# A change to a kernel

A Trainium2 kernel in raw Bass. Each change is traced through the code before it is run; then its result is given, and at the end why.

## The inputs

From the reference program:

~~~python
kernel_name = 'mk_macaron_d2_jaxref_r8_0972d0'
~~~

The reference program's inputs, by name, type and shape:

~~~text
L0_attn_u: float32 [1, 2048, 512]
L0_attn_Lambda_ri: float32 [64, 2]
L0_attn_p_ri: float32 [64, 2]
L0_attn_q_ri: float32 [64, 2]
L0_attn_Vc_ri: float32 [64, 64, 2]
L0_attn_Ct_ri: float32 [1, 64, 2]
L0_attn_Bp: float32 [64, 1]
L0_attn_D: float32 [1]
L0_attn_log_step: float32 [1]
L0_ffn_qweight: int32 [512, 384]
L0_ffn_weight_scale: float32 [512, 1]
L0_ffn_weight_zero_point: float32 [512, 1]
L0_ffn_bias: float32 [512]
L1_attn_Lambda_ri: float32 [64, 2]
L1_attn_p_ri: float32 [64, 2]
L1_attn_q_ri: float32 [64, 2]
L1_attn_Vc_ri: float32 [64, 64, 2]
L1_attn_Ct_ri: float32 [1, 64, 2]
L1_attn_Bp: float32 [64, 1]
L1_attn_D: float32 [1]
L1_attn_log_step: float32 [1]
L1_ffn_W_gate: float32 [1376, 512]
L1_ffn_W_up: float32 [1376, 512]
L1_ffn_W_down: float32 [512, 1376]
~~~

## The kernel

This version passes the check below. Parts that the changes do not touch are left out, as marked.

~~~python
from contextlib import ExitStack
from dataclasses import dataclass
import numpy as np
import concourse.bass as bass
from concourse import mybir
F32 = mybir.dt.float32
F32R = mybir.dt.float32r
I32 = mybir.dt.int32
ALU = mybir.AluOpType
ACT = mybir.ActivationFunctionType
AX = mybir.AxisListType
P = 128
ROWS = 2048
D = 512
F = 1376
NS = 64
EPS = 1e-5
TILES = ROWS // P
KT = D // P
FT = (F + P - 1) // P
CONST_COLUMNS = 5
BLK = 4
STATS_AHEAD, RSTD_AHEAD, NORM_AHEAD, XT_AHEAD, BIAS_AHEAD = 7, 6, 5, 4, 1
LN_SLOTS = 8
SECOND_AT = TILES + 2
XT_SLOTS = 4
EMB_SLOTS = 2
UNITS = 4
UTILES = 8
STEPS = UNITS * FT
PASSES = 2 * FT
WD_RING = 3
HALF_D = D // 2
S4, A22, A11, A12, S2, S1, S3 = range(7)
A21_RAW = S4
RAW_BLOCKS = 4
FIRST_OPERANDS, LAST_OPERANDS = (A11, S3 + 1), (S4, A22 + 1)
B11, B21, B22, T1, T2, T3, T4N = range(7)
M1, M2, M6, M5, M7, M4, M3 = range(1, 8)
C11, U2, T_SUM, U3, C22, C21, C12 = range(1, 8)
READS = 7
HALF = KT // 2
(LAM_R, LAM_I, P_R, P_I, Q_R, Q_I, CT_R, CT_I, LOGSTEP, D_0, D_1) = range(11)
VC0 = 12
BP0 = VC0 + 2 * NS
IDENT, CAUSAL, TWIST_C1, TWIST_S, TWIST_C2 = 0, P, 2 * P, 4 * P, 6 * P
NPLUS = 8 * P
FOLD = NPLUS + 2 * KT
TABCOLS = FOLD + HALF
PARCOLS = BP0 + NS
@dataclass(frozen=True)
class Item:
    kind: str
    layer: int
    tile: int
    number: int
    x_from: tuple
def unit_tile(u, half, r):
    return UTILES * (u % 2) + 2 * r + half
def plan_items():
    items, last, counts = [], {}, {"light": 0, "prep": 0}
    def light(kind, layer, tile):
        n = counts["light"]
        items.append(Item(kind, layer, tile, n, last.get(tile, ("load", 0))))
        last[tile] = ("light", n + 1)
        counts["light"] = n + 1
    def prep(tile):
        items.append(Item("prep", 0, tile, counts["prep"], last[tile]))
        counts["prep"] += 1
    def ffn(u):
        for half in range(2):
            for r in range(BLK):
                last[unit_tile(u, half, r)] = ("ffn", UTILES * u + BLK * half + r + 1)
    for t in range(TILES):
        light("quant", 0, t)
    for t in range(TILES):
        light("conv", 0, t)
    after = {UTILES - 1 + p: (p,) for p in range(UTILES)}
    for t in range(TILES):
        light("quant", 0, t)
        for p in after.get(t, ()):
            prep(p)
    before_units = len(items)
    starts = {0: before_units}
    for t in range(UTILES, TILES):
        prep(t)
    ffn(0)
    starts[1] = len(items)
    for t in range(UTILES):
        light("conv", 1, t)
    for t in range(UTILES):
        prep(t)
    ffn(1)
    starts[2] = len(items)
    for t in range(UTILES, TILES):
        light("conv", 1, t)
    for t in range(UTILES, TILES):
        prep(t)
    starts[3] = len(items)
    return items, before_units, starts
ITEMS, PRE, UNIT_ITEMS = plan_items()
LIGHTS_BEFORE_UNITS = 3 * TILES
EMBEDDED = {0: 0, 1: UTILES, 2: UTILES, 3: 0}
STATS_OF_STEP = {u: {f: [] for f in range(FT)} for u in range(UNITS)}
for _u in range(UNITS - 1):
    for _e in range(EMBEDDED[_u]):
        STATS_OF_STEP[_u][_e].append(UNIT_ITEMS[_u] + _e)
    for _p in range(UTILES):
        _f = 7 + _p // 2 if EMBEDDED[_u] else 1 + _p
        STATS_OF_STEP[_u][_f].append(UNIT_ITEMS[_u] + EMBEDDED[_u] + _p)
PAIR_BEFORE_PASS = {-1: 0, 1: 1, 3: 2, 5: 3}
def pair_items(pair):
    u, s = pair // BLK, pair % BLK
    if u == 0:
        return [n for n in range(PRE) if ITEMS[n].kind == "prep" and ITEMS[n].number // 2 == pair]
    n = UNIT_ITEMS[u - 1] + EMBEDDED[u - 1] + 2 * s
    return [n, n + 1]
def is_light(n):
    return ITEMS[n].kind != "prep"
def tp_bank(n):
    if n < PRE:
        return n % 4
    if is_light(n):
        return 2
    s, i = (ITEMS[n].number % UTILES) // 2, ITEMS[n].number % 2
    return (2 if s % 2 == 0 else 0) + i
def embedded_item(u, e):
    return UNIT_ITEMS[u] + e
def build(nc, x_in, params, qweight, qshift, qrows, qbias, wgu, wdown, cos_in, sin_in, omega_in, table_in, out):
    with ExitStack() as ctx:
        cursor = [(nc.sbuf_base + 255) // 256 * 256]
        def overlay(name, shape, dt, at):
            return nc.alloc_sbuf_tensor_at(name, shape, dt, offset=at)
        def nbytes(shape):
            return (int(np.prod(shape[1:])) * 4 + 31) // 32 * 32
        def sb(name, shape, dt):
            at = cursor[0]
            cursor[0] += nbytes(shape)
            return overlay(name, shape, dt, at), at
        def sem(name):
            return ctx.enter_context(nc.semaphore(name))
        X, _ = sb("x_rows", [P, TILES, D], F32)
# ... lines 143 to 154 left out
        GU, _ = sb("gate_up", [P, 3, D], F32)
        TMP1, tmp1_at = sb("pair_work", [P, 3, D], F32)
        LN, _ = sb("normalised", [P, LN_SLOTS, D], F32)
# ... lines 158 to 165 left out
        silu_warm, _ = sb("silu_of_a_constant", [P, 1], F32)
        assert cursor[0] <= nc.sbuf_usable_end, (cursor[0], nc.sbuf_usable_end)
        Wr = overlay("raw_weights", [P, 2, 2, 7, 2 * P], F32, w_at)
        WDr = overlay("raw_down", [P, WD_RING, 2, D], F32, wd_at)
        saved_w = nc.dram_tensor("saved_weights", (FT, P, 2, 7, 2 * P), F32).ap()
        saved_wd = nc.dram_tensor("saved_down", (FT, P, 2, D), F32).ap()
        m1, u2, u3 = SNAP[:, 0, :], SNAP[:, 1, :], SNAP[:, 2, :]
        g0, u1, g1 = GU[:, 0, :], GU[:, 1, :], GU[:, 2, :]
        XF = [overlay(f"pair_first_{i}", [P, 2, P], F32, at) for i, at in enumerate((snap_at, tmp1_at))]
        XG = [overlay(f"pair_second_{i}", [P, 2, P], F32, at + 1024) for i, at in enumerate((snap_at, tmp1_at))]
        TS = [overlay(f"pair_sums_{i}", [P, 4, 2, P], F32, at + 2048) for i, at in enumerate((snap_at, tmp1_at))]
        XTh = overlay("xt_hi", [P, KT, XT_SLOTS, P], F32R, r_at)
        XTl = overlay("xt_lo", [P, KT, XT_SLOTS, P], F32R, r_at + 4 * KT * XT_SLOTS * P)
        Qh = overlay("dequant_hi", [P, KT, D], F32R, h1_at)
        Ql = overlay("dequant_lo", [P, KT, D], F32R, h1_at + 4 * KT * D)
# ... lines 181 to 183 left out
        TOEh, TOEl = (TOE0h, TOE1h), (TOE0l, TOE1l)
        assert 8 * KT * D + 12 * D <= FT * D * 4
        sc = [op_at]
        def scratch(name, shape, dt=F32):
            t = overlay(name, shape, dt, sc[0])
            sc[0] += nbytes(shape)
            return t
# ... lines 191 to 222 left out
        toe = scratch("toeplitz_f32", [P, 2, D])
        assert sc[0] <= w_at + 4 * 7 * 2 * P
        ONES, HALVES = 0, 1
        front = [ctx.enter_context(nc.psum_tensor(f"front{i}", [P, D], F32)) for i in range(4)]
        acc = [ctx.enter_context(nc.psum_tensor(f"acc{i}", [P, D], F32)) for i in range(BLK)]
        def sum_of(k, product):
            return front[(7 * k + product) % 2]
# ... lines 230 to 240 left out
        x_first_in = [sem("x_in_tiles_0_1"), sem("x_in_tiles_2_3")]
        x_in_sem = {g: sem(f"x_in_{g}") for g in range(1, TILES // BLK)}
        setup_dve = sem("setup_dve")
        setup_pool = sem("setup_pool")
# ... lines 245 to 284 left out
        wd_saved = [sem(f"wd_saved_{i}") for i in range(WD_RING)]
        wd_in = [sem(f"wd_in_{i}") for i in range(WD_RING)]
        w_step = sem("weight_sums")
        w_hi = sem("weight_hi")
        w_ready = sem("weight_ready")
        wd_hi = sem("down_weight_hi")
        wd_ready = sem("down_weight_ready")
        m_ready = sem("product_ready")
        snap_done = sem("snapshot_done")
        front_read = sem("front_read")
        silu_done = sem("silu_done")
        first_made = sem("first_hidden_made")
        h1_made = sem("second_hidden_made")
        hid_hi = sem("hidden_hi_done")
        hid_ready = sem("hidden_ready")
        pass_done = sem("down_pass_done")
        down_ready = sem("down_ready")
        pair_copied = sem("pair_copied")
        pair_hi = sem("pair_hi")
        pair_step = sem("pair_sums_made")
        pair_lo = sem("pair_lo")
        sums_hi = sem("pair_sums_hi")
        sums_lo = sem("pair_sums_lo")
        block = ctx.enter_context(nc.Block())
        x_v = x_in.rearrange("o (t p) d -> p (o t) d", p=P)
        out_v = out.rearrange("o (t p) d -> p (o t) d", p=P)
        LOADS_OF_X = {**{t: x_first_in[t // 2] for t in range(BLK)}, **{t: x_in_sem[t // BLK] for t in range(BLK, TILES)}}
        QUANTS_BEFORE = {0: 0, 2: TILES}
        def x_tile(t):
            return X[:, t:t + 1, :].rearrange("p o d -> p (o d)")
        def wait_rows(eng, n):
            source, count = ITEMS[n].x_from
            if source == "load":
                eng.wait_ge(LOADS_OF_X[ITEMS[n].tile], 16)
            elif source == "light":
                eng.wait_ge(light_updated, count)
            else:
                eng.wait_ge(ffn_updated, count)
        def wait_pass(eng, q):
            if q % FT == FT - 1:
                eng.wait_ge(down_ready, (q // FT + 1) * BLK)
            else:
                eng.wait_ge(pass_done, q // FT * (FT - 1) + q % FT + 1)
        def xt_buffers(n):
            l = ITEMS[n].number
            if n < PRE:
                return XTh[:, :, l % XT_SLOTS, :], XTl[:, :, l % XT_SLOTS, :], XT_SLOTS
            return XEh[:, :, l % EMB_SLOTS, :], XEl[:, :, l % EMB_SLOTS, :], EMB_SLOTS
        def sum_bank(n):
            l = ITEMS[n].number
            if n >= PRE:
                return front[3]
            return acc[l % 2] if l < TILES else acc[(l + 1) % (BLK - 1)]
        def quant_number(n):
            l = ITEMS[n].number
            return l if l < TILES else l - TILES
        def stats_step(dve, n):
            wait_rows(dve, n)
            if n >= LN_SLOTS:
                dve.wait_ge(norm_done, n - LN_SLOTS + 1)
            nc.vector.bn_stats(bnst[:, n % LN_SLOTS, :], x_tile(ITEMS[n].tile)).then_inc(stats_raw, 1)
        def aggregate_step(dve, n):
            dve.wait_ge(stats_raw, n + 1)
            nc.vector.bn_aggr(mv[:, n % LN_SLOTS, :], bnst[:, n % LN_SLOTS, :]).then_inc(stats_ready, 1)
        def rstd_step(pool, n):
            slot = n % LN_SLOTS
            pool.wait_ge(stats_ready, n + 1)
            nc.gpsimd.tensor_tensor(minus_mean[:, slot, :], mv[:, slot, 0:1], consts[:, 2:3], ALU.mult
                                    ).then_inc(mean_negated, 1)
            nc.gpsimd.tensor_tensor(veps[:, slot, :], mv[:, slot, 1:2], consts[:, 0:1], ALU.add).then_inc(eps_added, 1)
            pool.wait_ge(eps_added, n + 1)
            nc.gpsimd.tensor_tensor(rstd[:, slot, :], veps[:, slot, :], consts[:, 1:2], ALU.pow).then_inc(rstd_made, 1)
            pool.wait_ge(rstd_made, n + 1)
            pool.wait_ge(mean_negated, n + 1)
            nc.gpsimd.tensor_tensor(nmr[:, slot, :], minus_mean[:, slot, :], rstd[:, slot, :], ALU.mult
                                    ).then_inc(rstd_ready, 1)
        def norm_step(act, n):
            slot = n % LN_SLOTS
            if n >= LN_SLOTS:
                act.wait_ge(transposed, n - LN_SLOTS + 1)
            act.wait_ge(rstd_ready, n + 1)
            nc.scalar.activation(LN[:, slot, :], x_tile(ITEMS[n].tile), ACT.Identity, bias=nmr[:, slot, :],
                                 scale=rstd[:, slot, :]).then_inc(norm_done, 1)
        def transpose_step(pe, n):
            pe.wait_ge(norm_done, n + 1)
            o = front[tp_bank(n)]
            for j in range(KT):
                last = nc.tensor.transpose(o[:, j * P:(j + 1) * P], LN[:, n % LN_SLOTS, j * P:(j + 1) * P], ident[:])
            last.then_inc(transposed, 1)
        def bank(n):
            return front[tp_bank(n)][:, :].rearrange("p (j r) -> p j r", j=KT)
        def xt_hi_step(act, n):
            hi, _, slots = xt_buffers(n)
            l = ITEMS[n].number
            if l >= slots:
                act.wait_ge(acc_ready, l - slots + 1)
            act.wait_ge(transposed, n + 1)
            nc.scalar.activation(hi, bank(n), ACT.Copy).then_inc(xt_hi_done, 1)
        def xt_lo_step(dve, n):
            hi, lo, _ = xt_buffers(n)
            dve.wait_ge(xt_hi_done, ITEMS[n].number + 1)
            nc.vector.tensor_tensor(lo, bank(n), hi.bitcast(F32), ALU.subtract).then_inc(xt_ready, 1)
        def update_step(dve, n):
            dve.wait_ge(acc_ready, ITEMS[n].number + 1)
            xt = x_tile(ITEMS[n].tile)
            nc.vector.tensor_tensor(xt, sum_bank(n)[:], xt, ALU.add).then_inc(light_updated, 1)
        def operand(t, first, last, s):
            return t[:, first:last, :, s * P:(s + 1) * P]
        def pair_copies(act, pair):
# ... lines 394 to 396 left out
            if pair >= 2:
                act.wait_ge(pair_step, 4 * (pair - 1))
            if pair >= BLK and s == 0:
                act.wait_ge(front_read, READS * FT * (pair // BLK))
            nc.scalar.activation(XF[w][:], bank(a)[:, 0:2, :], ACT.Copy).then_inc(pair_copied, 1)
# ... lines 402 to 421 left out
        def pair_lows(dve, pair):
            s = pair % BLK
            a, b = pair_items(pair)
            nc.vector.tensor_tensor(operand(OPl, B11, B21 + 1, s), bank(a).rearrange("p (h j) r -> p h j r", h=2),
                                    operand(OPh, B11, B21 + 1, s).bitcast(F32), ALU.subtract).then_inc(pair_lo, 1)
            nc.vector.tensor_tensor(operand(OPl, B22, B22 + 1, s), bank(b)[:, 2:4, :].unsqueeze(1),
                                    operand(OPh, B22, B22 + 1, s).bitcast(F32), ALU.subtract).then_inc(pair_lo, 1)
        def sums_hi_step(act, pair):
            act.wait_ge(pair_step, 4 * pair + 4)
            nc.scalar.activation(operand(OPh, T1, T4N + 1, pair % BLK), TS[pair % 2][:], ACT.Copy).then_inc(sums_hi, 1)
        def sums_lo_step(pool, pair, which):
            s, w = pair % BLK, pair % 2
            pool.wait_ge(sums_hi, pair + 1)
            for i in which:
                nc.gpsimd.tensor_tensor(operand(OPl, T1 + i, T1 + i + 1, s), TS[w][:, i:i + 1, :, :],
                                        operand(OPh, T1 + i, T1 + i + 1, s).bitcast(F32), ALU.subtract
                                        ).then_inc(sums_lo, 1)
        def wait_pair_banks(eng, pair):
            eng.wait_ge(pair_lo, 2 * pair + 2)
        def second_of_pair(n):
            return n < PRE and ITEMS[n].kind == "prep" and ITEMS[n].number % 2 == 1
        HI, LO = 0, 1
        def flat(t, k, part, first, last):
            return t[:, k % 2, part, first:last, :].rearrange("p o c -> p (o c)")
        def weight_hi(act, k, first, last):
            if first == A22:
                act.wait_ge(w_in[k % 2], 16 * (k // 2 + 1))
            else:
                act.wait_ge(w_step, 4 * k + 4)
            nc.scalar.activation(flat(W, k, HI, first, last), flat(Wr, k, LO, first, last), ACT.Copy).then_inc(w_hi, 1)
        def weight_hi_raw(act, k):
            weight_hi(act, k, A22, A12 + 1)
        def weight_hi_sums(act, k):
            weight_hi(act, k, S2, S3 + 1)
            weight_hi(act, k, S4, S4 + 1)
        def raw_block(k, i):
            return flat(Wr, k, LO, i, i + 1)
        def weight_sums_a(dve, k):
            dve.wait_ge(w_in[k % 2], 16 * (k // 2 + 1))
            nc.vector.tensor_tensor(raw_block(k, S1), raw_block(k, A21_RAW), raw_block(k, A22), ALU.add).then_inc(w_step, 1)
            nc.vector.tensor_tensor(raw_block(k, S3), raw_block(k, A11), raw_block(k, A21_RAW), ALU.subtract
                                    ).then_inc(w_step, 1)
        def weight_sums_b(dve, k):
            dve.wait_ge(w_step, 4 * k + 2)
            nc.vector.tensor_tensor(raw_block(k, S2), raw_block(k, S1), raw_block(k, A11), ALU.subtract
                                    ).then_inc(w_step, 1)
            dve.wait_ge(w_step, 4 * k + 3)
            nc.vector.tensor_tensor(raw_block(k, S4), raw_block(k, A12), raw_block(k, S2), ALU.subtract
                                    ).then_inc(w_step, 1)
        def weight_lows(dve, k):
            dve.wait_ge(w_step, 4 * k + 4)
            for i, (first, last) in enumerate(((A22, A12 + 1), (S2, S3 + 1), (S4, S4 + 1))):
                dve.wait_ge(w_hi, 3 * k + i + 1)
                nc.vector.tensor_tensor(flat(W, k, LO, first, last), flat(Wr, k, LO, first, last),
                                        flat(W, k, HI, first, last).bitcast(F32), ALU.subtract).then_inc(w_ready, 1)
        def down_weight_hi(act, q):
            act.wait_ge(wd_in[q % WD_RING], 16 * (q // WD_RING + 1))
            nc.scalar.activation(WD[:, q % WD_RING, HI, :], WDr[:, q % WD_RING, LO, :], ACT.Copy).then_inc(wd_hi, 1)
        def down_weight_lo(pool, q):
            pool.wait_ge(wd_hi, q + 1)
            nc.gpsimd.tensor_tensor(WD[:, q % WD_RING, LO, :], WDr[:, q % WD_RING, LO, :],
                                    WD[:, q % WD_RING, HI, :].bitcast(F32), ALU.subtract).then_inc(wd_ready, 1)
        @block.sync
        def _(sp):
            sp.dma_start(par[:], params).then_inc(params_in, 16)
            def load_first_x(h):
                two = slice(2 * h, 2 * h + 2)
                sp.dma_start(X[:, two, :], x_v[:, two, :]).then_inc(x_first_in[h], 16)
            def load_quantised(j):
                sp.dma_start(qraw[:, j, :], qweight[:, j, :]).then_inc(quant_in[j], 16)
# ... lines 492 to 507 left out
            def load_raw(k):
                if k >= 2:
                    sp.wait_ge(m_ready, 7 * (k - 1))
                    sp.wait_ge(w_saved[k % 2], 16 * (k // 2))
                sp.dma_start(Wr[:, k % 2, LO, 0:RAW_BLOCKS, :].rearrange("p o c -> p (o c)"), wgu[:, k, :]
                             ).then_inc(w_in[k % 2], 16)
            def save_weights(k):
                sp.wait_ge(w_ready, 3 * (k + 1))
                sp.dma_start(saved_w[k].rearrange("p h o c -> p (h o c)"),
                             W[:, k % 2].rearrange("p h o c -> p (h o c)").bitcast(F32)).then_inc(w_saved[k % 2], 16)
            def load_raw_down(q):
                if q >= WD_RING:
                    wait_pass(sp, q - WD_RING)
                    sp.wait_ge(wd_saved[q % WD_RING], 16 * (q // WD_RING))
                sp.dma_start(WDr[:, q % WD_RING, LO, :], wdown[:, q, :]).then_inc(wd_in[q % WD_RING], 16)
            def save_down(q):
                sp.wait_ge(wd_ready, q + 1)
                sp.dma_start(saved_wd[q].rearrange("p h c -> p (h c)"),
                             WD[:, q % WD_RING].rearrange("p h c -> p (h c)").bitcast(F32)).then_inc(wd_saved[q % WD_RING], 16)
            def store(u, half, r0, r1):
                sp.wait_ge(ffn_updated, UTILES * u + BLK * half + r1)
                tiles = slice(unit_tile(u, half, r0), unit_tile(u, half, r1 - 1) + 1, 2)
                sp.dma_start(out_v[:, tiles, :], X[:, tiles, :]).then_inc(stored, 16)
# ... lines 531 to 555 left out
        def _(pool):
            TT = nc.gpsimd.tensor_tensor
            values = (EPS, -0.5, -1.0, float(np.e), 2.0)
            for i, value in enumerate(values):
                nc.gpsimd.memset(consts[:, i:i + 1], value).then_inc(const_ready, 1)
            nc.gpsimd.memset(rhs1[:], 0.0).then_inc(const_ready, 1)
            nc.gpsimd.memset(rhs2[:], 0.0).then_inc(const_ready, 1)
            assert len(values) == CONST_COLUMNS
            for i, value in enumerate((1.0, 0.5)):
                nc.gpsimd.memset(spread[:, i, :], value).then_inc(spread_ready, 1)
            pool.wait_ge(const_ready, CONST_COLUMNS + 2)
            minus, euler, two = consts[:, 2:3], consts[:, 3:4], consts[:, 4:5]
            chain = [0]
            def link(ins):
                chain[0] += 1
                ins.then_inc(setup_pool, 1)
                pool.wait_ge(setup_pool, chain[0])
            def col(c):
                return par[:, c:c + 1]
# ... lines 575 to 583 left out
            def dequant_lo(j):
                pool.wait_ge(dequant_hi, j + 1)
                TT(Ql[:, j, :], wq[:, j, :], Qh[:, j, :].bitcast(F32), ALU.subtract).then_inc(dequant_split, 1)
# ... lines 587 to 592 left out
            dequant_lo(2)
            for n in range(XT_SLOTS, RSTD_AHEAD):
                rstd_step(pool, n)
            def bias_step(n):
                pool.wait_ge(norm_done, n + 1)
                nc.gpsimd.tensor_tensor(x_tile(ITEMS[n].tile), x_tile(ITEMS[n].tile), biasB[:], ALU.add
                                        ).then_inc(bias_added, 1)
            NUMERATORS_AT = 1
            def numerators():
                pool.wait_ge(b_ready, 1)
                for a, (ur, ui) in enumerate(((CT_R, CT_I), (Q_R, Q_I))):
                    wide = lambda c: col(c).to_broadcast([P, 2])
                    TT(part[:, 0, :], vec[:, 0, :], wide(ur), ALU.mult)
# ... lines 606 to 609 left out
                    link(TT(num_i[:, a, :], part[:, 2, :], part[:, 3, :], ALU.subtract))
                pool.wait_ge(rstd_ready, NUMERATORS_AT + RSTD_AHEAD + 1)
                for layer in range(2):
                    rows = slice(layer * NS, layer * NS + NS)
# ... lines 614 to 621 left out
            def invert(c):
                cols = slice(c * P, (c + 1) * P)
                pool.wait_ge(den_recip, c + 1)
                TT(Rr[:, cols], den_r[:, cols], tmp[:, cols], ALU.mult).then_inc(inv_den_ready, 1)
                TT(Ri[:, cols], den_i[:, cols], tmp[:, cols], ALU.mult).then_inc(inv_den_ready, 1)
            pool.wait_ge(bias_ready, 1)
            for n in range(BIAS_AHEAD):
                bias_step(n)
            for n in range(PRE):
                if n + RSTD_AHEAD < PRE:
                    rstd_step(pool, n + RSTD_AHEAD)
                if n + BIAS_AHEAD < PRE and ITEMS[n + BIAS_AHEAD].kind == "quant":
                    bias_step(n + BIAS_AHEAD)
                if n == NUMERATORS_AT:
                    numerators()
# ... lines 637 to 641 left out
                for later, which in ((3, (0, 1)), (2, (2, 3))):
                    if n + later < PRE and second_of_pair(n + later):
                        sums_lo_step(pool, ITEMS[n + later].number // 2, which)
                if n == PRE - 3:
                    down_weight_lo(pool, 0)
            def load_split(k, operands, product, arrived):
                if k >= STEPS:
                    return
                f, o = k % FT, slice(*operands)
                pool.wait_ge(m_ready, 7 * (k - 2) + product)
                if k - 2 < FT:
                    pool.wait_ge(w_saved[k % 2], 16 * ((k - 2) // 2 + 1))
                if k < 2 * FT:
                    pool.wait_ge(w_saved[f % 2], 16 * (f // 2 + 1))
                nc.gpsimd.dma_start(W[:, k % 2, :, o, :].rearrange("p h o c -> p h (o c)"),
                                 saved_w[f][:, :, o, :].rearrange("p h o c -> p h (o c)")).then_inc(arrived[k % 2], 16)
            def load_down(q):
                if q >= UNITS * PASSES:
                    return
                f = q % FT
                wait_pass(pool, q - WD_RING)
                if q - WD_RING < FT:
                    pool.wait_ge(wd_saved[q % WD_RING], 16 * ((q - WD_RING) // WD_RING + 1))
                if q < 2 * FT:
                    pool.wait_ge(wd_saved[f % WD_RING], 16 * (f // WD_RING + 1))
                nc.gpsimd.dma_start(WD[:, q % WD_RING].rearrange("p h c -> p (h c)"),
                                    saved_wd[f].rearrange("p h c -> p (h c)")).then_inc(wd_split_in[q % WD_RING], 16)
            def second_hidden(k):
                f, u = k % FT, k // FT
                pool.wait_ge(silu_done, 2 * k + 2)
                pool.wait_ge(front_read, READS * k + C22)
                if u:
                    pool.wait_ge(hid_ready, PASSES * (u - 1) + FT + f + 1)
                TT(H1[:, f, :], g1, u1, ALU.mult).then_inc(h1_made, 1)
            for u in range(UNITS):
                for f in range(FT):
                    k, q = FT * u + f, PASSES * u + f
                    if f:
                        second_hidden(k - 1)
                    for n in STATS_OF_STEP[u].get(f - 1, ()):
                        rstd_step(pool, n)
                    if q + 1 < FT:
# ... lines 684 to 693 left out
                for j in range(-1, FT - 1):
                    load_down(PASSES * u + FT + j + WD_RING)
                    if u + 1 < UNITS and 1 <= j <= 2 * BLK:
                        sums_lo_step(pool, BLK * (u + 1) + (j - 1) // 2, (0, 1) if j % 2 else (2, 3))
        @block.scalar
        def _(act):
            def den_scale():
                act.wait_ge(coef_ready, 1)
                act.wait_ge(omega_in_sem, 16)
                nc.scalar.activation(den_r[:], om[:, 0, :], ACT.Copy, scale=small[:, 1:2]).then_inc(den_scaled, 1)
                nc.scalar.activation(den_i[:], om[:, 2, :], ACT.Copy, scale=small[:, 8:9]).then_inc(den_scaled, 1)
            def den_square():
                act.wait_ge(den_ready, 2)
                nc.scalar.activation(mag[:], den_r[:], ACT.Square).then_inc(den_squared, 1)
                nc.scalar.activation(tmp[:], den_i[:], ACT.Square).then_inc(den_squared, 1)
            def toe_round(layer):
                act.wait_ge(toe_ready, layer + 1)
                nc.scalar.activation(TOEh[layer][:], toe[:, layer, :], ACT.Copy).then_inc(toe_hi, 1)
            def dequant_round(j):
                act.wait_ge(dequant_ready, j + 1)
                nc.scalar.activation(Qh[:, j, :], wq[:, j, :], ACT.Copy).then_inc(dequant_hi, 1)
            act.wait_ge(const_ready, CONST_COLUMNS + 2)
            nc.scalar.activation(silu_warm[:], consts[:, 0:1], ACT.Silu)
            act.wait_ge(rows_spread, 3)
            nc.scalar.activation(biasB[:], acc[1][:], ACT.Copy).then_inc(bias_ready, 1)
            norm_step(act, 0)
            norm_step(act, 1)
            for j in range(KT):
                dequant_round(j)
                xt_hi_step(act, j)
                if j < 2:
                    norm_step(act, j + 2)
            norm_step(act, XT_SLOTS)
            den_scale()
            for n in range(PRE):
                m = n + XT_AHEAD
                if m < PRE and is_light(m):
                    xt_hi_step(act, m)
                elif m < PRE and second_of_pair(m):
                    pair_copies(act, ITEMS[m].number // 2)
                if n + NORM_AHEAD < PRE:
                    norm_step(act, n + NORM_AHEAD)
                if n + 3 < PRE and second_of_pair(n + 3):
                    sums_hi_step(act, ITEMS[n + 3].number // 2)
                if n == 1:
                    den_square()
                if n in (13, SECOND_AT + 6):
                    toe_round(0 if n == 13 else 1)
                if n == PRE - 6:
                    weight_hi_raw(act, 0)
                if n == PRE - 4:
                    weight_hi_sums(act, 0)
                    down_weight_hi(act, 0)
            def snapshot(k):
                act.wait_ge(m_ready, 7 * k + M1)
                nc.scalar.activation(m1, sum_of(k, M1)[:], ACT.Copy).then_inc(snap_done, 1)
            def silu(k, t, read):
                act.wait_ge(front_read, READS * k + read)
                nc.scalar.activation(t, t, ACT.Silu).then_inc(silu_done, 1)
            def hidden_hi(q, src):
                if q >= 2:
                    wait_pass(act, q - 2)
                nc.scalar.activation(Hh[:, q % 2, :], src, ACT.Copy).then_inc(hid_hi, 1)
            def second_hidden_hi(u, j):
                act.wait_ge(h1_made, FT * u + j + 1)
                hidden_hi(PASSES * u + FT + j, H1[:, j, :])
            for u in range(UNITS):
                for f in range(FT):
# ... lines 762 to 766 left out
                    if k + 1 < FT:
                        weight_hi_raw(act, k + 1)
                    for n in STATS_OF_STEP[u].get(f - 1, ()):
                        norm_step(act, n)
                    if k + 1 < FT:
                        weight_hi_sums(act, k + 1)
# ... lines 773 to 780 left out
                for j in range(FT):
                    if u + 1 < UNITS and j in (0, 2, 4, 6):
                        pair_copies(act, BLK * (u + 1) + j // 2)
                    if u + 1 < UNITS and j in (1, 3, 5, 7):
                        sums_hi_step(act, BLK * (u + 1) + j // 2)
                    if j + 1 < FT:
                        second_hidden_hi(u, j + 1)
                    if j == 1:
                        for n in STATS_OF_STEP[u][FT - 1]:
                            norm_step(act, n)
        @block.vector
        def _(dve):
            chain = [0]
            def link(ins):
                chain[0] += 1
                ins.then_inc(setup_dve, 1)
                dve.wait_ge(setup_dve, chain[0])
            V = nc.vector
            def col(c):
                return par[:, c:c + 1]
# ... lines 801 to 808 left out
            def dequantise(j):
                dve.wait_ge(quant_in[j], 16)
                link(V.tensor_scalar(qraw[:, j, :], qraw[:, j, :], qsh[:, 0:1], 63,
                                     ALU.logical_shift_right, ALU.bitwise_and))
                link(V.tensor_tensor(wq[:, j, :], qraw[:, j, :], acc[2][:], ALU.subtract))
                V.tensor_tensor(wq[:, j, :], wq[:, j, :], acc[3][:], ALU.mult).then_inc(dequant_ready, 1)
            def early_stats(n):
                stats_step(dve, n)
                aggregate_step(dve, n)
            early_stats(0)
# ... lines 819 to 834 left out
            xt_lo_step(dve, 3)
            for n in range(XT_SLOTS + 1, STATS_AHEAD):
                early_stats(n)
            def denominators_re():
                dve.wait_ge(den_scaled, 2)
                link(V.scalar_tensor_tensor(out=den_r[:], in0=om[:, 1, :], scalar=nlr, in1=den_r[:],
                                            op0=ALU.mult, op1=ALU.add))
                V.scalar_tensor_tensor(out=den_r[:], in0=om[:, 2, :], scalar=col(LAM_I), in1=den_r[:],
                                       op0=ALU.mult, op1=ALU.add).then_inc(den_ready, 1)
            def denominators_im():
                V.scalar_tensor_tensor(out=den_i[:], in0=om[:, 1, :], scalar=nli, in1=den_i[:],
                                       op0=ALU.mult, op1=ALU.add).then_inc(den_ready, 1)
            def reciprocal(c):
                cols = slice(c * P, (c + 1) * P)
                dve.wait_ge(mag_ready, 1)
                V.reciprocal(tmp[:, cols], mag[:, cols]).then_inc(den_recip, 1)
            def cauchy_sum(a, b, ri):
                return kk[:, :, :, 4 * ri + 2 * a + b]
            plus = [tab[:, NPLUS + ri * KT:NPLUS + (ri + 1) * KT].unsqueeze(2).to_broadcast([P, KT, 2]) for ri in range(2)]
            w = [cm[:, i] for i in range(16)]
            def cmul(o_r, o_i, ar, ai, br, bi):
                V.tensor_tensor(w[12], ar, br, ALU.mult)
                V.tensor_tensor(w[13], ai, bi, ALU.mult)
                V.tensor_tensor(w[14], ar, bi, ALU.mult)
                link(V.tensor_tensor(w[15], ai, br, ALU.mult))
                V.tensor_tensor(o_r, w[12], w[13], ALU.subtract)
                link(V.tensor_tensor(o_i, w[14], w[15], ALU.add))
            def resolvent():
                dve.wait_ge(cauchy_ready, 1)
                dve.wait_ge(tables_in, 16)
                link(V.tensor_copy(kk[:].rearrange("p c l e -> p (c l e)"), acc[2][:, 0:KT * 16]))
                cmul(w[0], w[1], cauchy_sum(1, 1, 0), cauchy_sum(1, 1, 1), plus[0], plus[1])
                link(V.tensor_scalar(w[0], w[0], 1.0, None, ALU.add))
                V.tensor_tensor(w[2], w[0], w[0], ALU.mult)
                link(V.tensor_tensor(w[3], w[1], w[1], ALU.mult))
                link(V.tensor_tensor(w[2], w[2], w[3], ALU.add))
                link(V.reciprocal(w[3], w[2]))
                V.tensor_tensor(w[0], w[0], w[3], ALU.mult)
                link(V.scalar_tensor_tensor(out=w[1], in0=w[1], scalar=-1.0, in1=w[3], op0=ALU.mult, op1=ALU.mult))
            def roots():
                cmul(w[4], w[5], cauchy_sum(0, 1, 0), cauchy_sum(0, 1, 1), cauchy_sum(1, 0, 0), cauchy_sum(1, 0, 1))
                cmul(w[6], w[7], w[4], w[5], plus[0], plus[1])
                cmul(w[8], w[9], w[6], w[7], w[0], w[1])
                V.tensor_tensor(w[10], cauchy_sum(0, 0, 0), w[8], ALU.subtract)
                link(V.tensor_tensor(w[11], cauchy_sum(0, 0, 1), w[9], ALU.subtract))
                V.tensor_scalar(at_r[:], w[10], 2.0 / D, None, ALU.mult)
                link(V.tensor_scalar(at_i[:], w[11], 2.0 / D, None, ALU.mult))
            even, odd = fold[:, 4], fold[:, 5]
            def fold_roots():
                apart = tab[:, FOLD:FOLD + HALF].unsqueeze(2).to_broadcast([P, HALF, 2])
                r, r_, i, i_ = at_r[:, 0:HALF], at_r[:, HALF:KT], at_i[:, 0:HALF], at_i[:, HALF:KT]
                V.tensor_tensor(fold[:, 0], r_, apart, ALU.mult)
                link(V.tensor_tensor(fold[:, 1], i, i_, ALU.subtract))
                V.tensor_tensor(even, r, fold[:, 0], ALU.add)
                V.tensor_tensor(fold[:, 2], fold[:, 1], apart, ALU.mult)
                link(V.tensor_tensor(fold[:, 3], r_, fold[:, 0], ALU.subtract))
                link(V.tensor_tensor(odd, fold[:, 2], fold[:, 3], ALU.add))
            def twist(layer, parts=range(HALF)):
                for c in parts:
                    e, o = even[:, c, layer:layer + 1], odd[:, c, layer:layer + 1]
                    c1, sn, c2 = (tab[:, at + c * P:at + (c + 1) * P] for at in (TWIST_C1, TWIST_S, TWIST_C2))
                    V.tensor_scalar(tw[:, 0, :], sn, o, None, ALU.mult)
                    link(V.tensor_scalar(tw[:, 1, :], c2, o, None, ALU.mult))
                    V.scalar_tensor_tensor(out=A1[:, layer, c, :], in0=c1, scalar=e, in1=tw[:, 0, :],
                                           op0=ALU.mult, op1=ALU.add)
                    last = V.scalar_tensor_tensor(out=A2[:, layer, c, :], in0=sn, scalar=e, in1=tw[:, 1, :],
                                                  op0=ALU.mult, op1=ALU.subtract)
                    if c < HALF - 1:
                        link(last)
                    else:
                        last.then_inc(twisted_ready, 1)
            def strip(layer):
                dve.wait_ge(toeplitz_sum, layer + 1)
                link(V.tensor_copy(toe[:, layer, :], acc[2 + layer][:]))
                link(V.tensor_tensor(toe[:, layer, 0:P], toe[:, layer, 0:P], tab[:, CAUSAL:CAUSAL + P], ALU.mult))
                V.scalar_tensor_tensor(out=toe[:, layer, 0:P], in0=tab[:, IDENT:IDENT + P], scalar=col(D_0 + layer),
                                       in1=toe[:, layer, 0:P], op0=ALU.mult, op1=ALU.add).then_inc(toe_ready, 1)
            def strip_lo(layer):
                dve.wait_ge(toe_hi, layer + 1)
                V.tensor_tensor(TOEl[layer][:], toe[:, layer, :], TOEh[layer][:].bitcast(F32),
                                ALU.subtract).then_inc(toe_split, 1)
            for n in range(PRE):
                if n + STATS_AHEAD < PRE:
                    stats_step(dve, n + STATS_AHEAD)
                if ITEMS[n].kind == "quant":
                    dve.wait_ge(bias_added, quant_number(n) + 1)
                if is_light(n):
                    update_step(dve, n)
                m = n + XT_AHEAD
                if m < PRE and is_light(m):
                    xt_lo_step(dve, m)
                elif m < PRE and second_of_pair(m):
                    pair_sums(dve, ITEMS[m].number // 2)
                    pair_lows(dve, ITEMS[m].number // 2)
                if n + STATS_AHEAD < PRE:
                    aggregate_step(dve, n + STATS_AHEAD)
                if n == 0:
                    denominators_re()
                if n == 1:
                    denominators_im()
                if n in range(3, 3 + KT):
                    reciprocal(n - 3)
                if n == 8:
                    resolvent()
                if n == 9:
                    roots()
                if n == 10:
                    fold_roots()
                    twist(0)
                if n == SECOND_AT:
                    twist(1, (0,))
                if n == SECOND_AT + 2:
                    twist(1, (1,))
                if n in (14, SECOND_AT + 7):
                    strip_lo(0 if n == 14 else 1)
                if n in (13, SECOND_AT + 6):
                    strip(0 if n == 13 else 1)
                if n == PRE - 6:
                    weight_sums_a(dve, 0)
                if n == PRE - 5:
                    weight_sums_b(dve, 0)
                if n == PRE - 3:
                    weight_lows(dve, 0)
            def add(k, product, read, out, other):
                dve.wait_ge(m_ready, 7 * k + product)
                assert read in (C11, U2, T_SUM, U3, C22, C21, C12)
                V.tensor_tensor(out, sum_of(k, product)[:], other, ALU.add).then_inc(front_read, 1)
            def first_gate(k):
                dve.wait_ge(snap_done, k + 1)
                if k:
                    dve.wait_ge(hid_ready, (k - 1) // FT * PASSES + (k - 1) % FT + 1)
                add(k, M2, C11, g0, m1)
            def middle_sums_a(k):
                add(k, M6, U2, u2, m1)
            def middle_sums_b(k):
                dve.wait_ge(front_read, READS * k + U2)
                if k:
                    dve.wait_ge(h1_made, k)
                add(k, M5, T_SUM, g1, u2)
            def middle_sums_c(k):
                add(k, M7, U3, u3, u2)
                dve.wait_ge(front_read, READS * k + T_SUM)
                add(k, M7, C22, u1, g1)
            def first_hidden(k):
                dve.wait_ge(front_read, READS * k + U3)
                add(k, M4, C21, u3, u3)
                dve.wait_ge(front_read, READS * k + C21)
                dve.wait_ge(silu_done, 2 * k + 1)
                V.tensor_tensor(g0, u3, g0, ALU.mult).then_inc(first_made, 1)
            def second_gate(k):
                add(k, M3, C12, g1, g1)
            def hidden_lo(q, src):
                dve.wait_ge(hid_hi, q + 1)
                V.tensor_tensor(Hl[:, q % 2, :], src, Hh[:, q % 2, :].bitcast(F32), ALU.subtract).then_inc(hid_ready, 1)
            def ffn_update(u, half, r):
                dve.wait_ge(down_ready, UTILES * u + BLK * half + r + 1)
                xt = x_tile(unit_tile(u, half, r))
                V.scalar_tensor_tensor(out=xt, in0=acc[r][:], scalar=0.5, in1=xt, op0=ALU.mult, op1=ALU.add
                                       ).then_inc(ffn_updated, 1)
            for u in range(UNITS):
                for f in range(FT):
# ... lines 996 to 1004 left out
                    if k + 1 < FT:
                        weight_lows(dve, k + 1)
                    if f == 0 and u:
                        for r in range(BLK):
                            ffn_update(u - 1, 1, r)
                    if 2 <= f < 2 + EMBEDDED[u]:
                        update_step(dve, embedded_item(u, f - 2))
                    for n in STATS_OF_STEP[u][f]:
                        stats_step(dve, n)
                        aggregate_step(dve, n)
                    if 1 <= f <= EMBEDDED[u]:
# ... lines 1016 to 1023 left out
                for j in range(FT):
                    if u + 1 < UNITS and j in (0, 2, 4, 6):
                        pair_sums(dve, BLK * (u + 1) + j // 2)
                    if u + 1 < UNITS and j in (1, 3, 5, 7):
                        pair_lows(dve, BLK * (u + 1) + j // 2)
                    if j + 1 < FT:
# ... lines 1030 to 1033 left out
        def _(pe):
            T = nc.tensor
# ... lines 1036 to 1040 left out
            pe.wait_ge(ident_in, 16)
            for n in range(XT_AHEAD):
                transpose_step(pe, n)
            def products(n):
# ... lines 1045 to 1047 left out
                for j in range(KT):
                    if it.kind == "quant":
                        wh, wl, lo = Qh[:, j, :], Ql[:, j, :], 0
                        if it.number == 0 and j < KT - 1:
                            pe.wait_ge(dequant_split, j + 1)
                        if it.number == 0 and j == KT - 1:
                            pe.wait_ge(dequant_split_last, 1)
                        if it.number == 1 and j == 0:
                            pe.wait_ge(bias_ready, 1)
                    else:
                        wh, wl, lo = TOEh[it.layer][:, 0:D - j * P], TOEl[it.layer][:, 0:D - j * P], j * P
                    o = o_all[:, lo:D]
# ... lines 1060 to 1063 left out
            def cauchy():
                pe.wait_ge(inv_den_ready, 2 * KT)
                pe.wait_ge(numer_ready, 8)
                for c in range(KT):
                    o = acc[2][:, c * 16:(c + 1) * 16]
                    T.matmul(o, Rr[:, c * P:(c + 1) * P], rhs1[:].rearrange("p l e -> p (l e)"), start=True, stop=False)
                    last = T.matmul(o, Ri[:, c * P:(c + 1) * P], rhs2[:].rearrange("p l e -> p (l e)"),
                                    start=False, stop=True)
                last.then_inc(cauchy_ready, 1)
            def toeplitz(layer):
                pe.wait_ge(twisted_ready, layer + 1)
                pe.wait_ge(waves_in, 32)
                for c in range(HALF):
                    T.matmul(acc[2 + layer][:], A1[:, layer, c, :], cosT[:, c, :], start=(c == 0), stop=False)
                    last = T.matmul(acc[2 + layer][:], A2[:, layer, c, :], sinT[:, c, :], start=False,
                                    stop=(c == HALF - 1))
                last.then_inc(toeplitz_sum, 1)
            for n in range(PRE):
                l = ITEMS[n].number
                if is_light(n):
                    pe.wait_ge(xt_ready, l + 1)
                    if ITEMS[n].kind == "conv":
                        pe.wait_ge(toe_split, ITEMS[n].layer + 1)
                    if 2 <= l < TILES:
                        pe.wait_ge(light_updated, l - 1)
                    if l >= TILES:
                        pe.wait_ge(light_updated, l - 2)
                    products(n)
# ... lines 1092 to 1101 left out
            def down(q, rs):
# ... lines 1103 to 1109 left out
                for r in rs:
                    if f == 0 and half:
                        pe.wait_ge(ffn_updated, UTILES * u + r + 1)
                    elif f == 0 and u:
                        pe.wait_ge(ffn_updated, UTILES * (u - 1) + BLK + r + 1)
                    elif f == 0:
                        pe.wait_ge(light_updated, LIGHTS_BEFORE_UNITS)
# ... lines 1117 to 1125 left out
            def embedded_products(n):
                l = ITEMS[n].number
                pe.wait_ge(xt_ready, l + 1)
                pe.wait_ge(toe_split, ITEMS[n].layer + 1)
                if n in UNIT_ITEMS.values():
                    wait_pair_banks(pe, ITEMS[n - 1].number // 2 - 1)
                pe.wait_ge(light_updated, l)
                products(n)
            def embedded_transposes(n):
                if n in UNIT_ITEMS.values():
                    wait_pair_banks(pe, ITEMS[n - 1].number // 2 - 1)
                else:
                    pe.wait_ge(xt_ready, ITEMS[n].number)
                transpose_step(pe, n)
            def pair_transposes(pair):
# ... lines 1141 to 1153 left out
            ALL = list(range(BLK))
            def product(k, which, a, b):
                o = sum_of(k, which)[:]
                for j in range(2):
                    wh, wl = (W[:, k % 2, part, a, j * P:(j + 1) * P] for part in (HI, LO))
                    xh, xl = OPh[:, b, j, :], OPl[:, b, j, :]
                    T.matmul(o, wh, xh, start=(j == 0), stop=False)
                    T.matmul(o, wh, xl, start=False, stop=False)
                    last = T.matmul(o, wl, xh, start=False, stop=(j == 1))
                last.then_inc(m_ready, 1)
# ... lines 1164 to 1211 left out
def constants():
# ... lines 1213 to 1233 left out
    return {
        "cos_in": f(rows(cos)), "sin_in": f(rows(sin)), "omega_in": f(np.stack([1 - wr, 1 + wr, wi])),
        "table_in": f(table), "qshift": np.tile(np.array([0, 6, 0, 0], np.int32), P // 4).reshape(P, 1),
# ... lines 1237 to 1251 left out
    def blocks(w):
        return np.pad(w.T, ((0, 0), (0, pad))).reshape(KT, P, FT, P).transpose(1, 2, 0, 3)
# ... lines 1254 to 1263 left out
_INS = ["x_in", "params", "qweight", "qshift", "qrows", "qbias", "wgu", "wdown", "cos_in", "sin_in", "omega_in",
        "table_in"]
def kernel(**inputs):
    import concourse.bacc as _bacc
    from concourse.bass_utils import run_bass_kernel_spmd as _run
    nc = _bacc.Bacc("TRN2", target_bir_lowering=False, num_devices=1)
    arrays = layout(inputs)
    args = [nc.dram_tensor(n, arrays[n].shape, mybir.dt.from_np(arrays[n].dtype), kind="ExternalInput").ap()
            for n in _INS]
    args.append(nc.dram_tensor("out", (1, ROWS, D), F32, kind="ExternalOutput").ap())
    build(nc, *args)
    r = _run(nc, [arrays], core_ids=[0])
    return r.results[0]["out"]
~~~

## The check

Each version is built for the chip and then run in the instruction-level simulator with its race detector on. The run must end, and the outputs must be finite and agree with the reference within bounds. A version can fail by a data race, a semaphore race, a deadlock, NaN or inf, wrong values, a read of memory that it has not written, or a refusal by the build. The simulator fills memory that was never written with NaN and refuses most reads of bytes that still belong to an earlier tile. The race detector takes semaphore waits and drains, with what follows from them, as order. Queue order serves between TensorE's matmuls and transposes, except in the row-tile case below; on another engine it does not order a compute instruction's write after an earlier compute instruction's read, whatever the distance. It also counts as data races, when nothing orders them, two engines on one PSUM bank and 32-partition quadrant, reads included; two matmuls from different row tiles of one tiling mode into one bank and quadrant; and two Pool instructions in which different Q7 cores both read or both write the same 16 partitions, the cores being counted from each operand's start partition. A wait on an engine's compute instruction covers its earlier compute instructions. Most reads of SBUF or PSUM bytes last written under another tensor's name are refused, padding included.

## Change 1, to the kernel above

~~~diff
--- before.py
+++ after.py
@@ -20,7 +20,7 @@
 FT = (F + P - 1) // P
 CONST_COLUMNS = 5
 BLK = 4
-STATS_AHEAD, RSTD_AHEAD, NORM_AHEAD, XT_AHEAD, BIAS_AHEAD = 7, 6, 5, 4, 1
+STATS_AHEAD, RSTD_AHEAD, NORM_AHEAD, XT_AHEAD, BIAS_AHEAD = 8, 7, 6, 4, 1
 LN_SLOTS = 8
 SECOND_AT = TILES + 2
 XT_SLOTS = 4
@@ -73,13 +73,19 @@
                 last[unit_tile(u, half, r)] = ("ffn", UTILES * u + BLK * half + r + 1)
     for t in range(TILES):
         light("quant", 0, t)
-    for t in range(TILES):
+    for t in range(UTILES):
         light("conv", 0, t)
-    after = {UTILES - 1 + p: (p,) for p in range(UTILES)}
-    for t in range(TILES):
+    for t in range(UTILES // 2):
         light("quant", 0, t)
-        for p in after.get(t, ()):
-            prep(p)
+        light("conv", 0, UTILES + t)
+    for step in ("q4 c12 p0 q5 p1 c13", "q6 c14 p2 q7 p3 c15", "q8 q9 p4 q10 p5 q11", "q12 p6 q13 p7 q14 q15"):
+        for word in step.split():
+            if word[0] == "p":
+                prep(int(word[1:]))
+            else:
+                light({"q": "quant", "c": "conv"}[word[0]], 0, int(word[1:]))
+    assert all(i.x_from[0] == "load" or n - next(m for m, o in enumerate(items) if o.kind != "prep"
+               and o.number == i.x_from[1] - 1) >= STATS_AHEAD for n, i in enumerate(items))
     before_units = len(items)
     starts = {0: before_units}
     for t in range(UTILES, TILES):
@@ -309,7 +315,6 @@
         x_v = x_in.rearrange("o (t p) d -> p (o t) d", p=P)
         out_v = out.rearrange("o (t p) d -> p (o t) d", p=P)
         LOADS_OF_X = {**{t: x_first_in[t // 2] for t in range(BLK)}, **{t: x_in_sem[t // BLK] for t in range(BLK, TILES)}}
-        QUANTS_BEFORE = {0: 0, 2: TILES}
         def x_tile(t):
             return X[:, t:t + 1, :].rearrange("p o d -> p (o d)")
         def wait_rows(eng, n):
@@ -336,8 +341,7 @@
                 return front[3]
             return acc[l % 2] if l < TILES else acc[(l + 1) % (BLK - 1)]
         def quant_number(n):
-            l = ITEMS[n].number
-            return l if l < TILES else l - TILES
+            return sum(1 for m in range(n) if ITEMS[m].kind == "quant")
         def stats_step(dve, n):
             wait_rows(dve, n)
             if n >= LN_SLOTS:
@@ -914,12 +918,12 @@
                 V.tensor_tensor(TOEl[layer][:], toe[:, layer, :], TOEh[layer][:].bitcast(F32),
                                 ALU.subtract).then_inc(toe_split, 1)
             for n in range(PRE):
-                if n + STATS_AHEAD < PRE:
-                    stats_step(dve, n + STATS_AHEAD)
                 if ITEMS[n].kind == "quant":
                     dve.wait_ge(bias_added, quant_number(n) + 1)
                 if is_light(n):
                     update_step(dve, n)
+                if n + STATS_AHEAD < PRE:
+                    stats_step(dve, n + STATS_AHEAD)
                 m = n + XT_AHEAD
                 if m < PRE and is_light(m):
                     xt_lo_step(dve, m)
~~~

### Trace

1. The diff, in order:
 - Constants: STATS_AHEAD 7→8, RSTD_AHEAD 6→7, NORM_AHEAD 5→6. They set the start of the loops feeding `bnst`, `mv`, `rstd`, `nmr` and `LN` (8 slots), and semaphores `stats_raw`, `stats_ready`, `rstd_ready`, `norm_done`.
 - `plan_items`: interleaves the second half of conv 0 with the second quant pass and the preps, and adds an assert on distance.
 - `QUANTS_BEFORE` is removed.
 - `quant_number` becomes a count over ITEMS; it feeds the wait on `bias_added`.
 - Vector main loop: `stats_step(n + STATS_AHEAD)` moves behind the update of item n.

2. New plan by hand. q0..q15 are n=0..15 and c0..c7 are n=16..23. Then q0 c8 q1 c9 q2 c10 q3 c11 fill n=24..31. The four strings give q4=32, c12=33, p0=34, q5=35, p1=36, c13=37; q6=38, c14=39, p2=40, q7=41, p3=42, c15=43; q8=44, q9=45, p4=46, q10=47, p5=48, q11=49; q12=50, p6=51, q13=52, p7=53, q14=54, q15=55. Thus PRE = 56, with 48 lights and 8 preps, so LIGHTS_BEFORE_UNITS = 3*16 still agrees.

3. Does the assert refuse the build? Distances to the producing item: q0 at 24 from c0 at 16 is 8; q1 is 26−17 = 9; c8 is 25−8 = 17; p0 is 34−24 = 10; p1 36−26 = 10; p3 42−30 = 12; p7 53−41 = 12; q15 55−43 = 12. The smallest is 8, equal to STATS_AHEAD, so it holds.

4. Can the moved `stats_step` wait on an update not yet issued? At trip n, item n+8 needs an update from item n or earlier. `update_step(dve, n)` now stands just before. At n=16, stats of item 24 wait `light_updated` ≥ 17, and item 16 is light 16, whose update is the 17th increment. The order serves exactly this case.

5. Does `quant_number` match the Pool? `bias_step` runs for quants in item order: `ITEMS[n + BIAS_AHEAD].kind == "quant"`. For n=24, 16 quants precede and the wait is 17; the Pool's 17th bias add is that of item 24. It matches. No printed line uses `QUANTS_BEFORE`; left-out lines are not guessed at.

6. Slots with STATS_AHEAD equal to LN_SLOTS = 8. Could stats of item n+8 overwrite `bnst` or `mv` slot n%8 while the Pool reads `mv`? `dve.wait_ge(norm_done, n - LN_SLOTS + 1)` follows `act.wait_ge(rstd_ready, n + 1)`, which follows the Pool's `mean_negated` and `eps_added`. Those waits cover the reads of `mv`, so the aggregate cannot overtake them.

7. Pair spacing: p0/p1 at 34/36, p2/p3 at 40/42, p4/p5 at 46/48, p6/p7 at 51/53. Transposition banks n%4 are 2/0, 0/2, 2/0, 3/1, distinct within each pair. `pair_copies`, `pair_sums` and `pair_transposes` are partly left out, so nothing further is claimed there.

8. Prologues against the new ahead values, engine by engine. Vector: `for n in range(XT_SLOTS + 1, STATS_AHEAD)` gives stats 5, 6, 7, and the main loop begins at 0+8 = 8. Items 0 to 4 belong to the earlier, partly left-out part. This is continuous.
 Pool: `for n in range(XT_SLOTS, RSTD_AHEAD)` gives rstd 4, 5, 6, and the main loop begins at 7. Also continuous.

9. Scalar: is the prologue tied to NORM_AHEAD? The lines are `norm_step(act, 0)`, `norm_step(act, 1)`, then `if j < 2: norm_step(act, j + 2)` giving 2 and 3, then `norm_step(act, XT_SLOTS)` giving 4. Next come `den_scale()` and `for n in range(PRE)`, with `if n + NORM_AHEAD < PRE: norm_step(act, n + NORM_AHEAD)`. At n=0 this is now item 6; before the diff it was 5. The prologue is printed whole and stops at 4, and the diff does not touch it. Item 5 gets no `norm_step` anywhere.

10. What follows on `norm_done`? Items 0..4 bring it to 5. On trip 0, `xt_hi_step(act, 4)` waits `transposed` ≥ 5, which needs only `norm_done` ≥ 5, so it passes. Then `norm_step(act, 6)` waits `rstd_ready` ≥ 7, supplied by the Pool prologue, writes `LN[:, 6, :]` and raises `norm_done` to 6.

11. `transpose_step(pe, 5)` waits `norm_done` ≥ 6 and so is released by item 6's increment. It reads `LN[:, 5 % 8, ...]`, slot 5. Who wrote slot 5? Only `norm_step` writes LN in the printed lines, and the next user of slot 5 is item 13, which waits `transposed` ≥ 6, that is, after this very transpose. So the read is of bytes never written, NaN in the simulator. The TensorE transpose is a matmul pass against identity, and its result would go to `front[1]`, then to XTh/XTl through `xt_hi_step(act, 5)` and `xt_lo_step(dve, 5)` and into the sum for tile 5.

12. Could the run stop before that read? The transpose of item 5 needs only trip 0 of the Scalar loop. Vector and Pool reach it: rstd 5 and 6 come from prologues, and stats 5 to 7 need only loads of x. No cycle lies before it.

13. Is there a race alongside? Bias of item 5 waits `norm_done` ≥ 6; norm 6 waited `rstd_ready` ≥ 7, which lies behind stats of item 5, so that write to the tile of item 5 is ordered after its read. Later bias adds wait for one norm more than their own, so they are late rather than early.

14. The end of the pre-pass: norm of item 55 raises `norm_done` only to 55. `transpose_step` of item 55 needs 56. `xt_hi_step(act, 55)` at trip 51 waits `transposed` ≥ 56 on the engine that would have to issue any further norm. That is a certain hang, but it lies some fifty items after the unwritten read.

15. Forecast. The reordering, the bias count and the slot reuse hold. The Scalar prologue covers 0..4 while the loop now starts at 6, so norm 5 is missing. The first failure met is TensorE reading LN slot 5 before anything wrote it; NaN flowing onwards and the later hang at item 55 rank behind it. The read itself is the cause, so a read of never-written memory is the expected report, with a NaN report the nearest alternative.

Verdict before the run: it reads memory that it has not written, or goes out of bounds (chance of passing: 2 in 100).

### Result

The version produced NaN or inf.

~~~text
NonfiniteError: front1 has 65536 nan elements, 100%
~~~

## Trying a fix

Step 9 found the fault: the Scalar prologue ends with `norm_step(act, XT_SLOTS)`, item 4, while the loop starts at item 6. As step 11 traced, item 5 goes to `front[1]`; the message's `front1`, 65536 NaN elements at 100%, is its whole 128 by 512 bank. The prologue must run up to `NORM_AHEAD`.

~~~diff
--- before.py
+++ after.py
@@ -728,5 +728,6 @@
                 if j < 2:
                     norm_step(act, j + 2)
-            norm_step(act, XT_SLOTS)
+            for n in range(XT_SLOTS, NORM_AHEAD):
+                norm_step(act, n)
             den_scale()
             for n in range(PRE):
~~~

The prologue now normalises items 4 and 5, so slot 5 is written before its transpose and `norm_done` counts every item, ending at 56 for the pre-pass; the hang of step 14 goes too. The added wait, `rstd_ready` at 6, is met by Pool's prologue, which does not need `den_scale`. The remaining risk is in left-out lines: bank waits of the TensorE loop, or an overlay of the layer 0 Toeplitz buffers, which conv tiles now read beside the first pairs. Chance of passing: 80 in 100.

The patched version passed the check.

The pass confirms that item 5's missing `norm_step` was the fault and that no second one lay behind it in the simulator; the patched version was not run on a chip. The patch cures it and keeps every line of the change. `den_scale()` now stands behind the wait for `rstd_ready` ≥ 6. The Vector and Pool prologues are already tied to their constants, so nothing else needs mending.

## Why change 1 failed

Prologue and loop must together cover each item once. The Scalar prologue stops at `XT_SLOTS`, item 4, so the old NORM_AHEAD of 5 made trip 0 continue exactly there; only that value protected the hand-written lines.

The semaphore gave no protection, since `norm_done` counts steps and not items.

A chip would be harmed too (not run): item 5 would be transposed from whatever bytes the slot held, and the count left one short would then hang at item 55.

The trace in hindsight. Step 9 decided the case, and steps 10 and 11 followed it correctly to slot 5 and `front[1]`.

Step 15 is false in "a read of never-written memory is the expected report": the report was `NonfiniteError`, which the step held as the nearest alternative.

Step 10 omits that `xt_hi_step(act, 4)` also waits `acc_ready` ≥ 4 − 4 + 1 = 1. Steps 10 and 12 rest partly on the left-out TensorE loop lines; step 7 keeps to the printed `tp_bank` and claims nothing of the left-out pair code.

Step 14's hang recounts: 5 + 50 norms = 55 against 56. It was not reached in the run, and the patched version lacks it. That version's pass bears out steps 3 to 8 as far as the simulator goes.

To carry over. When a look-ahead constant of a software pipeline is changed, check on each engine that the prologue's last item plus one equals the main loop's first item, above all where the prologue is written out by hand. A counting semaphore can let the consumer through on the next item's increment.
